# A change to a kernel

A Trainium2 kernel in Tile for eight cores. Each change is traced through the code before it is run; then its result is given, and at the end why.

## The inputs

From the reference program:

~~~python
kernel_name = 'mk_cond_seq_d1_seqx_r4_ce6ba9'
~~~

The reference program's inputs, by name, type and shape, before any split over the cores:

~~~text
x: bfloat16 [8, 256, 256]
cond_1024: bfloat16 [8, 256]
L0_cond_w_qkv: bfloat16 [256, 768]
L0_cond_b_qkv: bfloat16 [768]
L0_cond_w_proj: bfloat16 [256, 256]
L0_cond_b_proj: bfloat16 [256]
L0_cond_w_ada: bfloat16 [256, 1536]
L0_cond_b_ada: bfloat16 [1536]
L0_cond_w1: bfloat16 [256, 1024]
L0_cond_b1: bfloat16 [1024]
L0_cond_w2: bfloat16 [1024, 256]
L0_cond_b2: bfloat16 [256]
~~~

## The kernel

This version passes the check below.

~~~python
from contextlib import ExitStack
import concourse.bass as bass
from concourse import mybir
from concourse.kernels.custom_comms.operand import get_peer_info
from concourse.libnrt import PhysicalAddress
from concourse.masks import make_identity
F32 = mybir.dt.float32
BF16 = mybir.dt.bfloat16
ALU = mybir.AluOpType
ACT = mybir.ActivationFunctionType
AX = mybir.AxisListType
def input_shard_spec():
    return {
        "x": (("core_a", "core_b", "hbm"), None, None),
        "cond_1024": (("core_a", "core_b", "hbm"), None),
    }
def kernel(tc, ins, outs):
    nc = tc.nc
    x = ins["x"]
    cond = ins["cond_1024"]
    w_qkv, b_qkv = ins["L0_cond_w_qkv"], ins["L0_cond_b_qkv"]
    w_proj, b_proj = ins["L0_cond_w_proj"], ins["L0_cond_b_proj"]
    w_ada, b_ada = ins["L0_cond_w_ada"], ins["L0_cond_b_ada"]
    w1, b1 = ins["L0_cond_w1"], ins["L0_cond_b1"]
    w2, b2 = ins["L0_cond_w2"], ins["L0_cond_b2"]
    out = outs[0]
    EPS = 1e-6
    C, H, D, FF = 256, 16, 16, 1024
    mm = nc.tensor.matmul
    with (
        tc.sbuf_pool(name="const", bufs=1) as cp,
        tc.sbuf_pool(name="work", bufs=1) as wp,
        tc.sbuf_pool(name="pt", bufs=8) as ptp,
        tc.psum_pool(name="ps_s", bufs=3) as psS,
        tc.psum_pool(name="ps_m", bufs=1) as psM,
        tc.manual_schedule(),
        ExitStack() as stack,
    ):
        xt = cp.tile([128, 2, C], BF16, name="xt")
        ct = cp.tile([128, 2], BF16, name="ct")
        wa = [cp.tile([128, 2, n], BF16, name=f"wa{i}") for i, n in enumerate((512, 256, 512, 256))]
        wa_off = (0, 512, 768, 1280)
        wq = cp.tile([128, 2, 768], BF16, name="wq")
        wpr = cp.tile([128, 2, C], BF16, name="wpr")
        w1t = cp.tile([128, 2, FF], BF16, name="w1t")
        w2t = cp.tile([128, 8, C], BF16, name="w2t")
        ba = cp.tile([128, 128], BF16, name="ba")
        bq = cp.tile([128, 128], BF16, name="bq")
        b1t = cp.tile([128, 128], BF16, name="b1t")
        bp = cp.tile([128, C], BF16, name="bp")
        b2t = cp.tile([128, C], BF16, name="b2t")
        ones = cp.tile([128, 128], BF16, name="ones")
        zer = cp.tile([128, 512], BF16, name="zer")
        ident = cp.tile([128, 128], BF16, name="ident")
        mhalf = cp.tile([128, 2], F32, name="mhalf")
        pmask = cp.tile([128, 2], F32, name="pmask")
        vaug = wp.tile([128, 2, H, D + 1], BF16, name="vaug")
        st = [wp.tile([128, 9], F32, name=f"st{i}") for i in range(4)]
        tp0 = psS.tile([128, 2, 512], F32, name="tp0", tag="s")
        k0 = psS.tile([128, 2, 512], F32, name="k0", tag="s")
        tp1 = psS.tile([128, 2, 512], F32, name="tp1", tag="s")
        pm = [psM.tile([128, 512], F32, name=f"pm{i}") for i in range(2)]
        wada_v = w_ada.rearrange("(p j) n -> p j n", j=2)
        def load_wa(i):
            nc.sync.dma_start(out=wa[i][:], in_=wada_v[:, :, wa_off[i] : wa_off[i] + wa[i].shape[2]])
        def row(ap):
            return ap.rearrange("(o n) -> o n", o=1)
        def rows(ap):
            return ap.rearrange("(c p) -> c p", p=128)
        def pick(c, n=128):
            return ident[:, c : c + 1].broadcast_to([128, n])
        res = [wp.tile([128, C], BF16, name=f"resb{j}") for j in range(2)]
        every = [wp.tile([128, 8, C], BF16, name=f"every{j}") for j in range(2)]
        out_v = out.rearrange("b (p j) c -> p j b c", j=2)
        BODY = (mybir.EngineType.PE, mybir.EngineType.Activation, mybir.EngineType.DVE, mybir.EngineType.Pool)
        ENGINES = (mybir.EngineType.Pool, mybir.EngineType.SP)
        NARM = 256
        def send(j):
            for arm in tc.SwitchCoreId(ENGINES, n=NARM):
                rank = arm.logical % 8
                chip = [PhysicalAddress(arm.pa.node_id, arm.pa.rid, pnc) for pnc in range(8)]
                root = next(pa for pa in chip if pa.to_logical() % 8 == 0)
                masks = {pa.to_logical() % 8: get_peer_info(pa, root).peer_dma_mask for pa in chip}
                if j == 0 and rank == 0:
                    coll.wait_entry_barrier(synchronizes=[])
                if rank == 0:
                    nc.sync.dma_start(out=out_v[:, j, 0, :], in_=res[j][:])
                    coll.wait_inc(coll.sems[j], sum(masks[r].bit_count() for r in range(1, 8)), acquire=[every[j][:, 1:, :]])
                    nc.sync.dma_start(out=out_v[:, j, 1:, :], in_=every[j][:, 1:, :])
                else:
                    coll.remote_dma(
                        every[j][:, rank, :],
                        res[j][:],
                        remote_sem=coll.sems[j],
                        pid=root.pnc,
                        routing_id=root.rid,
                        dma_engine_mask=masks[rank],
                    )
        nc.vector.memzero(bq[:])
        nc.vector.memzero(ba[:])
        nc.sync.dma_start(out=xt[:], in_=x[0].rearrange("(p j) c -> p j c", j=2))
        nc.scalar.dma_start(out=ct[:], in_=cond[0].rearrange("(p j) -> p j", j=2))
        load_wa(0)
        nc.sync.dma_start(out=wq[:], in_=w_qkv.rearrange("(k p) n -> p k n", p=128))
        nc.vector.memzero(zer[:])
        nc.gpsimd.dma_start(out=ba[0:12, :], in_=rows(b_ada))
        nc.gpsimd.dma_start(out=bq[0:6, :], in_=rows(b_qkv))
        make_identity(nc, ident[:])
        nc.vector.memset(mhalf[:], -0.5)
        for i in range(4):
            nc.vector.memset(st[i][:, 6:8], 0.0)
            nc.vector.memset(st[i][:, 8:9], C * EPS)
        nc.vector.memset(ones[:], 1.0)
        nc.vector.memzero(bp[:])
        nc.vector.memzero(b1t[:])
        nc.vector.memzero(b2t[:])
        nc.vector.memset(vaug[:, :, :, D : D + 1], 1.0)
        for i in (2, 1, 3):
            load_wa(i)
        nc.sync.dma_start(out=wpr[:], in_=w_proj.rearrange("(k p) n -> p k n", p=128))
        nc.sync.dma_start(out=bp[0:1, :], in_=row(b_proj))
        nc.sync.dma_start(out=w2t[:], in_=w2.rearrange("(k p) n -> p k n", p=128))
        nc.sync.dma_start(out=b2t[0:1, :], in_=row(b2))
        nc.sync.dma_start(out=b1t[0:8, :], in_=rows(b1))
        nc.sync.dma_start(out=w1t[:], in_=w1.rearrange("(k p) n -> p k n", p=128))
        def dummy(n, ps):
            for _ in range(n):
                mm(ps, zer[:, 0:128], zer[:], start=True, stop=True)
        dummy(7, pm[1][:])
        touched = {}
        def bank(tile, b, inst):
            for o in touched.get((tile, 1 - b), ()):
                if o.ins.engine == inst.ins.engine:
                    continue
                tc.declare_no_dep(inst.ins, o.ins, reason="other PSUM bank of the tile")
            touched.setdefault((tile, b), []).append(inst)
            return inst
        coll = stack.enter_context(tc.collective(replica_groups=[list(range(8))], shared_outs=[every[0][:], every[1][:]], sems=2))
        en = wp.tile([128, 2], F32, name="en")
        sc = wp.tile([128, 2], BF16, name="sc")
        mv1 = wp.tile([128, 2, 2], F32, name="mv1")
        rs1 = wp.tile([128, 2], F32, name="rs1")
        xc = wp.tile([128, 2, C], BF16, name="xc")
        nc.scalar.activation(en[:], ct[:], ACT.Exp, scale=-1.0)
        for j in range(2):
            nc.vector.bn_stats(st[j][:, 0:6], xt[:, j, :])
        nc.vector.tensor_scalar(en[:], en[:], 1.0, None, ALU.add)
        for j in range(2):
            nc.vector.bn_aggr(mv1[:, j, :], st[j][:])
        nc.vector.reciprocal(en[:], en[:])
        nc.gpsimd.tensor_tensor(rs1[:], mv1[:, :, 1], mhalf[:], ALU.pow)
        nc.vector.tensor_tensor(sc[:], ct[:], en[:], ALU.mult)
        for j in range(2):
            nc.vector.tensor_scalar(xc[:, j, :], xt[:, j, :], mv1[:, j, 0:1], None, ALU.subtract)
        idv = ident[:].rearrange("p (s e d) -> p s e d", s=4, e=2)
        for e in range(2):
            nc.vector.tensor_reduce(pmask[:, e : e + 1], idv[:, :, e, :], AX.XY, ALU.add)
        def mod_mm(i, c0, ps, main):
            if not main:
                mm(ps, ba[:], ident[:, c0 : c0 + 4], start=True, stop=False, skip_group_check=True)
                return
            for col in range(4):
                for j in range(2):
                    mm(ps[:, col : col + 1], wa[i][:, j, col * 128 : (col + 1) * 128], sc[:, j : j + 1], start=False, stop=(j == 1), skip_group_check=True)
        def mod_evac(ps, name):
            m = wp.tile([128, 4], F32, name=name)
            nc.vector.tensor_copy(m[:, 0:2], ps[:, 0:2])
            nc.vector.tensor_scalar(m[:, 2:4], ps[:, 2:4], 1.0, None, ALU.add)
            return m
        def gate_mm(i, c0, ps, first):
            for b in range(2):
                mm(ps[:, b * 128 : (b + 1) * 128], pick(c0 + b), ba[:], start=(first and b == 0), stop=False, skip_group_check=True)
            for j in range(2):
                mm(ps, sc[:, j : j + 1].broadcast_to([128, 128]), wa[i][:, j, :], start=False, stop=(j == 1), skip_group_check=True)
        q0 = [pm[0][:, 0:128], tp1[:, 0, 128:256]]
        k1, q1 = pm[1][:, 0:256], pm[1][:, 256:512]
        def acc(ps, lhs, rhs, stop):
            return mm(ps, lhs, rhs, start=False, stop=stop, skip_group_check=True)
        def preset(ps, t, n, start):
            return mm(ps, bq[:], pick(t, n), start=start, stop=False, skip_group_check=True)
        mod_mm(0, 0, pm[1][:, 0:4], False)
        mod_mm(0, 0, pm[1][:, 0:4], True)
        for kc in range(2):
            bank("k0", kc, preset(k0[:, kc, 0:128], 2, 128, True))
        preset(q0[0], 0, 128, True)
        diag = wp.tile([128, 2, 128], BF16, name="diag")
        hT = wp.tile([128, 2, 256], BF16, name="hT")
        for j, tp in enumerate((tp0, tp1)):
            if j == 1:
                mod1 = mod_evac(pm[1][:, 0:4], "mod1")
            nc.vector.tensor_scalar(diag[:, j, :], ident[:], rs1[:, j : j + 1], None, ALU.mult)
            for cc in range(2):
                bank(f"tp{j}", cc, mm(tp[:, cc, 0:128], xc[:, j, cc * 128 : (cc + 1) * 128], diag[:, j, :], start=True, stop=True))
        for j, tp in enumerate((tp0, tp1)):
            js = slice(j * 128, (j + 1) * 128)
            bank(f"tp{j}", 0, nc.vector.tensor_scalar(hT[:, 0, js], tp[:, 0, 0:128], mod1[:, 2:3], mod1[:, 0:1], ALU.mult, ALU.add))
            bank(f"tp{j}", 1, nc.scalar.activation(hT[:, 1, js], tp[:, 1, 0:128], ACT.Identity, bias=mod1[:, 1:2], scale=mod1[:, 3:4]))
        preset(k1, 3, 256, True)
        preset(q1, 1, 256, False)
        qT = wp.tile([128, 2, 256], BF16, name="qT")
        kTm = wp.tile([128, 2, 2, 256], BF16, name="kTm")
        def w_k(t, k):
            return wq[:, k, 256 + t * 128 : 384 + t * 128]
        def w_q(t, k):
            return wq[:, k, t * 128 : (t + 1) * 128]
        for j in range(2):
            js = slice(j * 128, (j + 1) * 128)
            if j == 1:
                bank("tp1", 0, preset(q0[1], 0, 128, True))
            for k in range(2):
                bank("k0", j, acc(k0[:, j, 0:128], w_k(0, k), hT[:, k, js], k == 1))
            for k in range(2):
                m = acc(q0[j], w_q(0, k), hT[:, k, js], k == 1)
                if j == 1:
                    bank("tp1", 0, m)
        for k in range(2):
            acc(k1, w_k(1, k), hT[:, k, :], k == 1)
        for k in range(2):
            acc(q1, w_q(1, k), hT[:, k, :], k == 1)
        def k_evac(out, ps, n):
            return nc.vector.tensor_tensor(out, ps.unsqueeze(1).broadcast_to([128, 2, n]), pmask[:].unsqueeze(2).broadcast_to([128, 2, n]), ALU.mult)
        bank("k0", 0, k_evac(kTm[:, 0, :, 0:128], k0[:, 0, 0:128], 128))
        nc.scalar.copy(qT[:, 0, 0:128], q0[0])
        bank("k0", 1, k_evac(kTm[:, 0, :, 128:256], k0[:, 1, 0:128], 128))
        bank("tp1", 0, nc.vector.tensor_copy(qT[:, 0, 128:256], q0[1]))
        pts = {}
        def scores(j, t):
            ss = [psS.tile([128, 2, 2, 2, 128], F32, name="s", tag="s") for _ in range(2)]
            for kc in range(2):
                for e in range(2):
                    for a in range(4):
                        lo = 32 * a
                        mm(
                            ss[a // 2][:, a % 2, e, kc, :],
                            kTm[lo : lo + 32, t, e, kc * 128 : (kc + 1) * 128],
                            qT[lo : lo + 32, t, j * 128 : (j + 1) * 128],
                            start=True,
                            stop=True,
                            tile_position=(lo, 0),
                        )
            for half in range(2):
                pt = ptp.tile([128, 2, 2, 2, 128], BF16, name="pt")
                if (j, t, half) == (1, 1, 1):
                    for a in range(2):
                        nc.scalar.activation(pt[:, a], ss[half][:, a], ACT.Exp, scale=0.25)
                else:
                    nc.scalar.activation(pt[:], ss[half][:], ACT.Exp, scale=0.25)
                pts[(j, t, half)] = pt
        rz = wp.tile([128, 2, 2, 8, 1], F32, name="rz")
        attn = [wp.tile([128, 2, 8, D], BF16, name=f"attn{j}") for j in range(2)]
        attnT = [wp.tile([128, 2, 128], BF16, name=f"attnT{j}") for j in range(2)]
        def av_slot(j, t):
            return pm[(t + j) % 2][:, 0:136].rearrange("p (h d) -> p h d", h=8)
        def values(j, t, half):
            av = av_slot(j, t)
            pt = pts[(j, t, half)]
            for a in range(2):
                for e in range(2):
                    hh = 2 * (2 * half + a) + e
                    for kc in range(2):
                        mm(av[:, hh, :], pt[:, a, e, kc, :], vaug[:, kc, 8 * t + hh, :], start=(kc == 0), stop=(kc == 1))
        def recip(j, t):
            av = av_slot(j, t)
            nc.vector.reciprocal(rz[:, j, t], av[:, :, D : D + 1])
        def scale_av(j, t):
            av = av_slot(j, t)
            nc.vector.tensor_tensor(attn[j][:, t, :, :], av[:, :, 0:D], rz[:, j, t].broadcast_to([128, 8, D]), ALU.mult)
        def normalize(j, t):
            recip(j, t)
            scale_av(j, t)
        def attn_T(j, t, b):
            tpa = pm[b][:, 192:256].bitcast(BF16)
            nc.tensor.transpose(tpa, attn[j][:, t, :, :].rearrange("p h d -> p (h d)"), ident[:])
            nc.vector.tensor_copy(attnT[j][:, t, :], tpa)
        hT2 = [wp.tile([128, 2, 128], BF16, name=f"hT2{j}") for j in range(2)]
        ge = [wp.tile([128, 8, 128], BF16, name=f"ge{j}") for j in range(2)]
        diag2 = wp.tile([128, 2, 128], BF16, name="diag2")
        xc2 = wp.tile([128, 2, C], BF16, name="xc2")
        hps = {}
        def rstd(out, var):
            nc.gpsimd.tensor_tensor(out, var, mhalf[:, 0:1], ALU.pow)
        def hp_alloc(j):
            hps[j] = psS.tile([128, 8, 128], F32, name="hp", tag="s")
        def mlp1_bias(j, hf):
            cs = slice(4 * hf, 4 * hf + 4)
            pk = ident[:, cs].unsqueeze(2).broadcast_to([128, 4, 128])
            bank(f"hp{j}", hf, mm(hps[j][:, cs, :], b1t[:], pk, start=True, stop=False, skip_group_check=True))
        def mlp1(j, lo, hi):
            for k in range(2):
                for c in range(lo, hi):
                    bank(f"hp{j}", c // 4, mm(hps[j][:, c, :], w1t[:, k, c * 128 : (c + 1) * 128], hT2[j][:, k, :], start=False, stop=(k == 1), skip_group_check=True))
        def gelu(j, hf):
            bank(f"hp{j}", hf, nc.scalar.activation(ge[j][:, 4 * hf : 4 * hf + 4, :], hps[j][:, 4 * hf : 4 * hf + 4, :], ACT.Gelu_apprx_tanh))
        g12 = wp.tile([128, 2, C], F32, name="g12")
        g1, g2 = g12[:, 0, :], g12[:, 1, :]
        wpg = wp.tile([128, 2, C], BF16, name="wpg")
        bpg = wp.tile([128, C], BF16, name="bpg")
        w2g = wp.tile([128, 8, C], BF16, name="w2g")
        b2g = wp.tile([128, C], BF16, name="b2g")
        scores(0, 0)
        k_evac(kTm[:, 1], k1, 256)
        nc.vector.tensor_copy(qT[:, 1, :], q1)
        for kc in range(2):
            ps = pm[0][:, kc * 256 : (kc + 1) * 256]
            for b in range(2):
                mm(ps[:, b * 128 : (b + 1) * 128], pick(4 + b), bq[:], start=(kc == 0 and b == 0), stop=False, skip_group_check=True)
            for k in range(2):
                mm(ps, hT[:, k, kc * 128 : (kc + 1) * 128], wq[:, k, 512:768], start=False, stop=(k == 1), skip_group_check=True)
        nc.vector.tensor_copy(vaug[:, :, :, 0:D], pm[0][:].rearrange("p (k h d) -> p k h d", k=2, h=H))
        gate_mm(1, 4, pm[1][:, 0:256], True)
        nc.vector.tensor_copy(g1, pm[1][:, 0:256])
        nc.vector.tensor_tensor(bpg[:], bp[:], g1, ALU.mult)
        scores(0, 1)
        dummy(2, pm[0][:])
        gate_mm(3, 10, pm[1][:, 256:512], True)
        nc.vector.tensor_copy(g2, pm[1][:, 256:512])
        nc.vector.tensor_tensor(b2g[:], b2t[:], g2, ALU.mult)
        g1b, g2b = (g.unsqueeze(1).broadcast_to([128, 2, C]) for g in (g1, g2))
        def fold_w2(eng, q):
            eng.tensor_tensor(w2g[:, 2 * q : 2 * q + 2, :], w2t[:, 2 * q : 2 * q + 2, :], g2b, ALU.mult)
        nc.gpsimd.tensor_tensor(wpg[:], wpr[:], g1b, ALU.mult)
        for q in range(3):
            fold_w2(nc.gpsimd, q)
        mod_mm(2, 6, pm[0][:, 480:484], False)
        mod_mm(2, 6, pm[0][:, 480:484], True)
        values(0, 0, 0)
        values(0, 0, 1)
        normalize(0, 0)
        mod2 = mod_evac(pm[0][:, 480:484], "mod2")
        scores(1, 0)
        values(0, 1, 0)
        attn_T(0, 0, 0)
        values(0, 1, 1)
        normalize(0, 1)
        r0 = pm[0][:, 256:512]
        x1 = wp.tile([128, C], F32, name="x1")
        for t in range(2):
            mm(r0, attnT[0][:, t, :], wpg[:, t, :], start=(t == 0), stop=(t == 1), skip_group_check=True)
            if t == 0:
                mm(r0, ones[:], bpg[:], start=False, stop=False, skip_group_check=True)
                attn_T(0, 1, 1)
                scores(1, 1)
        nc.vector.tensor_tensor(x1[:], r0, xt[:, 0, :], ALU.add)
        ls0_mv = wp.tile([128, 2], F32, name="ls0_mv")
        ls0_rs = wp.tile([128, 1], F32, name="ls0_rs")
        values(1, 0, 0)
        values(1, 0, 1)
        recip(1, 0)
        nc.vector.bn_stats(st[2][:, 0:6], x1[:])
        scale_av(1, 0)
        nc.vector.bn_aggr(ls0_mv[:], st[2][:])
        rstd(ls0_rs[:], ls0_mv[:, 1:2])
        nc.vector.tensor_scalar(xc2[:, 0, :], x1[:], ls0_mv[:, 0:1], None, ALU.subtract)
        fin = psS.tile([128, 2, 512], F32, name="fin", tag="s")
        r1 = fin[:, 0, 0:256]
        m0 = fin[:, 1, 0:256]
        bank("fin", 0, mm(r1, ident[:], xt[:, 1, :], start=True, stop=False, skip_group_check=True))
        bank("fin", 0, mm(r1, ones[:], bpg[:], start=False, stop=False, skip_group_check=True))
        dummy(1, pm[0][:])
        hp_alloc(0)
        mlp1_bias(0, 0)
        values(1, 1, 0)
        attn_T(1, 0, 1)
        mlp1_bias(0, 1)
        nc.vector.tensor_scalar(diag2[:, 0, :], ident[:], ls0_rs[:], None, ALU.mult)
        gwarm = wp.tile([128, 1], BF16, name="gwarm")
        nc.scalar.activation(gwarm[:], mhalf[:, 0:1], ACT.Gelu_apprx_tanh)
        values(1, 1, 1)
        bank("fin", 0, mm(r1, attnT[1][:, 0, :], wpg[:, 0, :], start=False, stop=False, skip_group_check=True))
        recip(1, 1)
        scale_av(1, 1)
        tq0 = [pm[1][:, 256:384], fin[:, 1, 256:384]]
        mm(tq0[0], xc2[:, 0, 0:128], diag2[:, 0, :], start=True, stop=True)
        bank("fin", 1, mm(tq0[1], xc2[:, 0, 128:256], diag2[:, 0, :], start=True, stop=True))
        def hT2_dve(j, src):
            return nc.vector.tensor_scalar(hT2[j][:, 0, :], src, mod2[:, 2:3], mod2[:, 0:1], ALU.mult, ALU.add)
        def hT2_act(j, src):
            return nc.scalar.activation(hT2[j][:, 1, :], src, ACT.Identity, bias=mod2[:, 1:2], scale=mod2[:, 3:4])
        bank("fin", 1, hT2_act(0, tq0[1]))
        rzf = rz[:].rearrange("p j t h o -> p (j t h o)")
        bad = wp.tile([128, 2, 32], BF16, name="bad")
        nbad = wp.tile([1, 1], mybir.dt.int32, name="nbad")
        nc.gpsimd.tensor_scalar(bad[:, 0, :], rzf, 2.0**-80, None, ALU.is_lt)
        nc.gpsimd.tensor_scalar(bad[:, 1, :], rzf, 2.0**40, None, ALU.is_gt)
        fold_w2(nc.gpsimd, 3)
        hT2_dve(0, tq0[0])
        hp_alloc(1)
        mlp1_bias(1, 0)
        attn_T(1, 1, 0)
        mlp1_bias(1, 1)
        mm(pm[1][0:1, 400:464], ones[:, 0:1], bad[:].rearrange("p b h -> p (b h)"), start=True, stop=True)
        nc.vector.tensor_reduce(nbad[:], pm[1][0:1, 400:464], AX.X, ALU.max)
        bank("fin", 0, mm(r1, attnT[1][:, 1, :], wpg[:, 1, :], start=False, stop=True, skip_group_check=True))
        def safe_attention():
            sm = wp.tile([128, 4, 256], F32, name="sm")
            pb = wp.tile([128, 4, 256], BF16, name="pb")
            pT = wp.tile([128, 8, 128], BF16, name="pT")
            mx = wp.tile([128, 4], F32, name="mx")
            sc4 = hps[0][:].rearrange("p (h x) q -> p h (x q)", h=4)
            for j in range(2):
                for t in range(2):
                    for half in range(2):
                        for a in range(2):
                            lo = 32 * (2 * half + a)
                            for e in range(2):
                                mm(
                                    sc4[:, 2 * a + e, :],
                                    qT[lo : lo + 32, t, j * 128 : (j + 1) * 128],
                                    kTm[lo : lo + 32, t, e, :],
                                    start=True,
                                    stop=True,
                                    tile_position=(lo, 0),
                                )
                        nc.vector.tensor_reduce(mx[:], sc4, AX.X, ALU.max)
                        nc.vector.tensor_tensor(sm[:], sc4, mx[:].unsqueeze(2).broadcast_to([128, 4, 256]), ALU.subtract)
                        nc.scalar.activation(pb[:], sm[:], ACT.Exp, scale=0.25)
                        tpp = pm[0][:].bitcast(BF16).rearrange("p (h q) -> p h q", h=8)
                        for h in range(4):
                            for kc in range(2):
                                nc.tensor.transpose(tpp[:, 2 * h + kc, :], pb[:, h, kc * 128 : (kc + 1) * 128], ident[:])
                        nc.vector.tensor_copy(pT[:], tpp)
                        av = pm[1][:, 0:68].rearrange("p (h d) -> p h d", h=4)
                        for h in range(4):
                            for kc in range(2):
                                mm(av[:, h, :], pT[:, 2 * h + kc, :], vaug[:, kc, 8 * t + 4 * half + h, :], start=(kc == 0), stop=(kc == 1))
                        rq = rz[:, j, t, 4 * half : 4 * half + 4, :]
                        nc.vector.reciprocal(rq, av[:, :, D : D + 1])
                        nc.vector.tensor_tensor(attn[j][:, t, 4 * half : 4 * half + 4, :], av[:, :, 0:D], rq.broadcast_to([128, 4, D]), ALU.mult)
                    attn_T(j, t, t)
            r0 = pm[1][:, 256:512]
            mm(r0, ones[:], bpg[:], start=True, stop=False, skip_group_check=True)
            for t in range(2):
                mm(r0, attnT[0][:, t, :], wpg[:, t, :], start=False, stop=(t == 1), skip_group_check=True)
            nc.vector.tensor_tensor(x1[:], r0, xt[:, 0, :], ALU.add)
            nc.vector.bn_stats(st[2][:, 0:6], x1[:])
            nc.vector.bn_aggr(ls0_mv[:], st[2][:])
            rstd(ls0_rs[:], ls0_mv[:, 1:2])
            nc.vector.tensor_scalar(xc2[:, 0, :], x1[:], ls0_mv[:, 0:1], None, ALU.subtract)
            nc.vector.tensor_scalar(diag2[:, 0, :], ident[:], ls0_rs[:], None, ALU.mult)
            for cc in range(2):
                mm(pm[cc][:, 256:384], xc2[:, 0, cc * 128 : (cc + 1) * 128], diag2[:, 0, :], start=True, stop=True)
            hT2_dve(0, pm[0][:, 256:384])
            hT2_act(0, pm[1][:, 256:384])
            mlp1_bias(0, 0)
            mlp1_bias(0, 1)
            mlp1(0, 0, 4)
            mlp1(0, 4, 8)
            gelu(0, 0)
            gelu(0, 1)
            mlp2_bias(0, m0, True)
            mm(r1, ident[:], xt[:, 1, :], start=True, stop=False, skip_group_check=True)
            mm(r1, ones[:], bpg[:], start=False, stop=False, skip_group_check=True)
            for t in range(2):
                mm(r1, attnT[1][:, t, :], wpg[:, t, :], start=False, stop=(t == 1), skip_group_check=True)
            nc.vector.bn_stats(st[3][:, 0:6], r1)
            nc.vector.bn_aggr(ls1_mv[:], st[3][:])
            rstd(ls1_rs[:], ls1_mv[:, 1:2])
            nc.vector.tensor_scalar(xc2[:, 1, :], r1, ls1_mv[:, 0:1], None, ALU.subtract)
        def mlp2_bias(j, r, start):
            bank("fin", 1 - j, mm(r, ones[:], b2g[:], start=start, stop=False, skip_group_check=True))
        def mlp2(j, r, lo, hi):
            for c in range(lo, hi):
                bank("fin", 1 - j, mm(r, ge[j][:, c, :], w2g[:, c, :], start=False, stop=(c == 7), skip_group_check=True))
        ls1_mv = wp.tile([128, 2], F32, name="ls1_mv")
        ls1_rs = wp.tile([128, 1], F32, name="ls1_rs")
        bank("fin", 0, nc.vector.bn_stats(st[3][:, 0:6], r1))
        nc.vector.bn_aggr(ls1_mv[:], st[3][:])
        rstd(ls1_rs[:], ls1_mv[:, 1:2])
        bank("fin", 0, nc.vector.tensor_scalar(xc2[:, 1, :], r1, ls1_mv[:, 0:1], None, ALU.subtract))
        mlp1(0, 0, 4)
        gelu(0, 0)
        mlp2_bias(0, m0, True)
        mlp1(0, 4, 8)
        gelu(0, 1)
        unsafe = nc.values_load(nbad[:], engines=BODY, min_val=0, max_val=128, skip_runtime_bounds_check_because="a sum of 128 zeros and ones")
        with tc.If(unsafe != 0, preferred_fallthrough_block=False, label="unsafe"):
            safe_attention()
        nc.vector.tensor_scalar(diag2[:, 1, :], ident[:], ls1_rs[:], None, ALU.mult)
        for cc in range(2):
            mm(pm[cc][:, 0:128], xc2[:, 1, cc * 128 : (cc + 1) * 128], diag2[:, 1, :], start=True, stop=True)
        mlp2(0, m0, 0, 5)
        hT2_dve(1, pm[0][:, 0:128])
        hT2_act(1, pm[1][:, 0:128])
        mlp1(1, 0, 4)
        gelu(1, 0)
        mlp1(1, 4, 8)
        mlp2(0, m0, 5, 8)
        bank("fin", 1, nc.vector.tensor_tensor(res[0][:], m0, x1[:], ALU.add))
        send(0)
        mlp2_bias(1, r1, False)
        gelu(1, 1)
        mlp2(1, r1, 0, 4)
        mlp2(1, r1, 4, 8)
        bank("fin", 0, nc.vector.tensor_copy(res[1][:], r1))
        send(1)
~~~

## The check

Each version is built for the chip and then run in the instruction-level simulator with its race detector on. The run must end, and the outputs must be finite and agree with the reference within bounds. A version can fail by a data race, a semaphore race, a deadlock, NaN or inf, wrong values, a read of memory that it has not written, or a refusal by the build. The simulator fills memory that was never written with NaN and refuses most reads of bytes that still belong to an earlier tile. Tile gives a tile its slot at its first write; tiles of one tag take their slots in the order in which the code first writes them, while other ready work may be reordered; a deadlock over slots is found when the kernel is built. The race detector takes semaphore waits and drains, with what follows from them, as order. Queue order serves between TensorE's matmuls and transposes, except in the row-tile case below; on another engine it does not order a compute instruction's write after an earlier compute instruction's read, whatever the distance. It also counts as data races, when nothing orders them, two engines on one PSUM bank and 32-partition quadrant, reads included; two matmuls from different row tiles of one tiling mode into one bank and quadrant; and two Pool instructions in which different Q7 cores both read or both write the same 16 partitions, the cores being counted from each operand's start partition. A wait on an engine's compute instruction covers its earlier compute instructions. Most reads of SBUF or PSUM bytes last written under another tensor's name are refused, padding included.

## Change 1, to the kernel above

~~~diff
--- before.py
+++ after.py
@@ -250,7 +250,7 @@
         attn = [wp.tile([128, 2, 8, D], BF16, name=f"attn{j}") for j in range(2)]
         attnT = [wp.tile([128, 2, 128], BF16, name=f"attnT{j}") for j in range(2)]
         def av_slot(j, t):
-            return pm[(t + j) % 2][:, 0:136].rearrange("p (h d) -> p h d", h=8)
+            return pm[max(j, t)][:, 0:136].rearrange("p (h d) -> p h d", h=8)
         def values(j, t, half):
             av = av_slot(j, t)
             pt = pts[(j, t, half)]
@@ -268,27 +268,34 @@
         def normalize(j, t):
             recip(j, t)
             scale_av(j, t)
-        def attn_T(j, t, b):
-            tpa = pm[b][:, 192:256].bitcast(BF16)
-            nc.tensor.transpose(tpa, attn[j][:, t, :, :].rearrange("p h d -> p (h d)"), ident[:])
+        def attn_T(j, t, slot, in_bank=lambda i: i):
+            tpa = slot.bitcast(BF16)
+            in_bank(nc.tensor.transpose(tpa, attn[j][:, t, :, :].rearrange("p h d -> p (h d)"), ident[:]))
             nc.vector.tensor_copy(attnT[j][:, t, :], tpa)
         hT2 = [wp.tile([128, 2, 128], BF16, name=f"hT2{j}") for j in range(2)]
         ge = [wp.tile([128, 8, 128], BF16, name=f"ge{j}") for j in range(2)]
         diag2 = wp.tile([128, 2, 128], BF16, name="diag2")
         xc2 = wp.tile([128, 2, C], BF16, name="xc2")
         hps = {}
-        def rstd(out, var):
-            nc.gpsimd.tensor_tensor(out, var, mhalf[:, 0:1], ALU.pow)
         def hp_alloc(j):
             hps[j] = psS.tile([128, 8, 128], F32, name="hp", tag="s")
         def mlp1_bias(j, hf):
             cs = slice(4 * hf, 4 * hf + 4)
             pk = ident[:, cs].unsqueeze(2).broadcast_to([128, 4, 128])
             bank(f"hp{j}", hf, mm(hps[j][:, cs, :], b1t[:], pk, start=True, stop=False, skip_group_check=True))
-        def mlp1(j, lo, hi):
-            for k in range(2):
+        def mlp1(j, lo, hi, ks=(0, 1)):
+            for k in ks:
                 for c in range(lo, hi):
-                    bank(f"hp{j}", c // 4, mm(hps[j][:, c, :], w1t[:, k, c * 128 : (c + 1) * 128], hT2[j][:, k, :], start=False, stop=(k == 1), skip_group_check=True))
+                    bank(f"hp{j}", c // 4, mm(hps[j][:, c, :], w1t[:, k, c * 128 : (c + 1) * 128], hT2[j][:, k, :], start=False, stop=(k == ks[-1]), skip_group_check=True))
+        def mlp2_bias(j, r):
+            i = mm(r, ones[:], b2g[:], start=False, stop=False, skip_group_check=True)
+            if j == 1:
+                bank("fin", 0, i)
+        def mlp2(j, r, lo, hi):
+            for c in range(lo, hi):
+                i = mm(r, ge[j][:, c, :], w2g[:, c, :], start=False, stop=(c == 7), skip_group_check=True)
+                if j == 1:
+                    bank("fin", 0, i)
         def gelu(j, hf):
             bank(f"hp{j}", hf, nc.scalar.activation(ge[j][:, 4 * hf : 4 * hf + 4, :], hps[j][:, 4 * hf : 4 * hf + 4, :], ACT.Gelu_apprx_tanh))
         g12 = wp.tile([128, 2, C], F32, name="g12")
@@ -329,68 +336,87 @@
         mod2 = mod_evac(pm[0][:, 480:484], "mod2")
         scores(1, 0)
         values(0, 1, 0)
-        attn_T(0, 0, 0)
+        attn_T(0, 0, pm[0][:, 192:256])
         values(0, 1, 1)
         normalize(0, 1)
         r0 = pm[0][:, 256:512]
-        x1 = wp.tile([128, C], F32, name="x1")
-        for t in range(2):
-            mm(r0, attnT[0][:, t, :], wpg[:, t, :], start=(t == 0), stop=(t == 1), skip_group_check=True)
-            if t == 0:
-                mm(r0, ones[:], bpg[:], start=False, stop=False, skip_group_check=True)
-                attn_T(0, 1, 1)
-                scores(1, 1)
-        nc.vector.tensor_tensor(x1[:], r0, xt[:, 0, :], ALU.add)
-        ls0_mv = wp.tile([128, 2], F32, name="ls0_mv")
-        ls0_rs = wp.tile([128, 1], F32, name="ls0_rs")
-        values(1, 0, 0)
-        values(1, 0, 1)
-        recip(1, 0)
-        nc.vector.bn_stats(st[2][:, 0:6], x1[:])
-        scale_av(1, 0)
-        nc.vector.bn_aggr(ls0_mv[:], st[2][:])
-        rstd(ls0_rs[:], ls0_mv[:, 1:2])
-        nc.vector.tensor_scalar(xc2[:, 0, :], x1[:], ls0_mv[:, 0:1], None, ALU.subtract)
-        fin = psS.tile([128, 2, 512], F32, name="fin", tag="s")
-        r1 = fin[:, 0, 0:256]
-        m0 = fin[:, 1, 0:256]
-        bank("fin", 0, mm(r1, ident[:], xt[:, 1, :], start=True, stop=False, skip_group_check=True))
-        bank("fin", 0, mm(r1, ones[:], bpg[:], start=False, stop=False, skip_group_check=True))
-        dummy(1, pm[0][:])
-        hp_alloc(0)
-        mlp1_bias(0, 0)
-        values(1, 1, 0)
-        attn_T(1, 0, 1)
-        mlp1_bias(0, 1)
-        nc.vector.tensor_scalar(diag2[:, 0, :], ident[:], ls0_rs[:], None, ALU.mult)
-        gwarm = wp.tile([128, 1], BF16, name="gwarm")
-        nc.scalar.activation(gwarm[:], mhalf[:, 0:1], ACT.Gelu_apprx_tanh)
-        values(1, 1, 1)
-        bank("fin", 0, mm(r1, attnT[1][:, 0, :], wpg[:, 0, :], start=False, stop=False, skip_group_check=True))
-        recip(1, 1)
-        scale_av(1, 1)
-        tq0 = [pm[1][:, 256:384], fin[:, 1, 256:384]]
-        mm(tq0[0], xc2[:, 0, 0:128], diag2[:, 0, :], start=True, stop=True)
-        bank("fin", 1, mm(tq0[1], xc2[:, 0, 128:256], diag2[:, 0, :], start=True, stop=True))
+        def residual(r, j, in_bank=lambda i: i):
+            in_bank(mm(r, ident[:], xt[:, j, :], start=True, stop=False, skip_group_check=True))
+            in_bank(mm(r, ones[:], bpg[:], start=False, stop=False, skip_group_check=True))
+        def proj(r, j, t, in_bank=lambda i: i):
+            in_bank(mm(r, attnT[j][:, t, :], wpg[:, t, :], start=False, stop=(t == 1), skip_group_check=True))
+        def in_fin(b):
+            return lambda i: bank("fin", b, i)
+        residual(r0, 0)
+        proj(r0, 0, 0)
+        attn_T(0, 1, pm[1][:, 192:256])
+        scores(1, 1)
+        proj(r0, 0, 1)
+        ls_mv = [wp.tile([128, 2], F32, name=f"ls{j}_mv") for j in range(2)]
+        ls_rs = [wp.tile([128, 1], F32, name=f"ls{j}_rs") for j in range(2)]
+        def stats(j, r):
+            return nc.vector.bn_stats(st[2 + j][:, 0:6], r)
+        def mean_var(j):
+            nc.vector.bn_aggr(ls_mv[j][:], st[2 + j][:])
+        def rstd(j):
+            nc.gpsimd.tensor_tensor(ls_rs[j][:], ls_mv[j][:, 1:2], mhalf[:, 0:1], ALU.pow)
+        def center(j, r):
+            return nc.vector.tensor_scalar(xc2[:, j, :], r, ls_mv[j][:, 0:1], None, ALU.subtract)
+        def diag_std(j):
+            nc.vector.tensor_scalar(diag2[:, j, :], ident[:], ls_rs[j][:], None, ALU.mult)
+        def ln2_T(j, cc, ps):
+            return mm(ps, xc2[:, j, cc * 128 : (cc + 1) * 128], diag2[:, j, :], start=True, stop=True)
         def hT2_dve(j, src):
             return nc.vector.tensor_scalar(hT2[j][:, 0, :], src, mod2[:, 2:3], mod2[:, 0:1], ALU.mult, ALU.add)
         def hT2_act(j, src):
             return nc.scalar.activation(hT2[j][:, 1, :], src, ACT.Identity, bias=mod2[:, 1:2], scale=mod2[:, 3:4])
-        bank("fin", 1, hT2_act(0, tq0[1]))
+        values(1, 0, 0)
+        values(1, 0, 1)
+        stats(0, r0)
+        recip(1, 0)
+        mean_var(0)
+        rstd(0)
+        scale_av(1, 0)
+        center(0, r0)
+        fin = psS.tile([128, 2, 512], F32, name="fin", tag="s")
+        r1 = fin[:, 0, 0:256]
+        residual(r1, 1, in_fin(0))
+        in_fin(1)(mm(fin[:, 1, :], zer[:, 0:128], zer[:], start=True, stop=True))
+        hp_alloc(0)
+        mlp1_bias(0, 0)
+        values(1, 1, 0)
+        diag_std(0)
+        attn_T(1, 0, fin[:, 1, 384:448], in_fin(1))
+        tq0 = [fin[:, 1, 0:128], hps[0][:, 4, :]]
+        in_fin(1)(ln2_T(0, 0, tq0[0]))
+        bank("hp0", 1, ln2_T(0, 1, tq0[1]))
+        hT2_act(0, tq0[1])
+        gwarm = wp.tile([128, 1], BF16, name="gwarm")
+        nc.scalar.activation(gwarm[:], mhalf[:, 0:1], ACT.Gelu_apprx_tanh)
+        values(1, 1, 1)
+        recip(1, 1)
+        scale_av(1, 1)
+        in_fin(1)(hT2_dve(0, tq0[0]))
+        proj(r1, 1, 0, in_fin(0))
+        hp_alloc(1)
+        mlp1_bias(1, 0)
+        mlp1_bias(0, 1)
         rzf = rz[:].rearrange("p j t h o -> p (j t h o)")
         bad = wp.tile([128, 2, 32], BF16, name="bad")
         nbad = wp.tile([1, 1], mybir.dt.int32, name="nbad")
         nc.gpsimd.tensor_scalar(bad[:, 0, :], rzf, 2.0**-80, None, ALU.is_lt)
         nc.gpsimd.tensor_scalar(bad[:, 1, :], rzf, 2.0**40, None, ALU.is_gt)
         fold_w2(nc.gpsimd, 3)
-        hT2_dve(0, tq0[0])
-        hp_alloc(1)
-        mlp1_bias(1, 0)
-        attn_T(1, 1, 0)
-        mlp1_bias(1, 1)
+        attn_T(1, 1, fin[:, 1, 448:512], in_fin(1))
+        mlp1(0, 0, 4, (1,))
         mm(pm[1][0:1, 400:464], ones[:, 0:1], bad[:].rearrange("p b h -> p (b h)"), start=True, stop=True)
         nc.vector.tensor_reduce(nbad[:], pm[1][0:1, 400:464], AX.X, ALU.max)
-        bank("fin", 0, mm(r1, attnT[1][:, 1, :], wpg[:, 1, :], start=False, stop=True, skip_group_check=True))
+        proj(r1, 1, 1, in_fin(0))
+        mlp1(0, 0, 4, (0,))
+        gelu(0, 0)
+        mlp1(0, 4, 8, (1, 0))
+        gelu(0, 1)
+        mlp2_bias(0, r0)
         def safe_attention():
             sm = wp.tile([128, 4, 256], F32, name="sm")
             pb = wp.tile([128, 4, 256], BF16, name="pb")
@@ -414,7 +440,7 @@
                         nc.vector.tensor_reduce(mx[:], sc4, AX.X, ALU.max)
                         nc.vector.tensor_tensor(sm[:], sc4, mx[:].unsqueeze(2).broadcast_to([128, 4, 256]), ALU.subtract)
                         nc.scalar.activation(pb[:], sm[:], ACT.Exp, scale=0.25)
-                        tpp = pm[0][:].bitcast(BF16).rearrange("p (h q) -> p h q", h=8)
+                        tpp = fin[:, 1, :].bitcast(BF16).rearrange("p (h q) -> p h q", h=8)
                         for h in range(4):
                             for kc in range(2):
                                 nc.tensor.transpose(tpp[:, 2 * h + kc, :], pb[:, h, kc * 128 : (kc + 1) * 128], ident[:])
@@ -426,70 +452,50 @@
                         rq = rz[:, j, t, 4 * half : 4 * half + 4, :]
                         nc.vector.reciprocal(rq, av[:, :, D : D + 1])
                         nc.vector.tensor_tensor(attn[j][:, t, 4 * half : 4 * half + 4, :], av[:, :, 0:D], rq.broadcast_to([128, 4, D]), ALU.mult)
-                    attn_T(j, t, t)
-            r0 = pm[1][:, 256:512]
-            mm(r0, ones[:], bpg[:], start=True, stop=False, skip_group_check=True)
-            for t in range(2):
-                mm(r0, attnT[0][:, t, :], wpg[:, t, :], start=False, stop=(t == 1), skip_group_check=True)
-            nc.vector.tensor_tensor(x1[:], r0, xt[:, 0, :], ALU.add)
-            nc.vector.bn_stats(st[2][:, 0:6], x1[:])
-            nc.vector.bn_aggr(ls0_mv[:], st[2][:])
-            rstd(ls0_rs[:], ls0_mv[:, 1:2])
-            nc.vector.tensor_scalar(xc2[:, 0, :], x1[:], ls0_mv[:, 0:1], None, ALU.subtract)
-            nc.vector.tensor_scalar(diag2[:, 0, :], ident[:], ls0_rs[:], None, ALU.mult)
+                    attn_T(j, t, pm[1][:, 192:256])
+            for j, r in enumerate((r0, r1)):
+                residual(r, j)
+                for t in range(2):
+                    proj(r, j, t)
+                stats(j, r)
+                mean_var(j)
+            rstd(0)
+            center(0, r0)
+            diag_std(0)
+            tq = [pm[1][:, 256:384], fin[:, 1, 256:384]]
             for cc in range(2):
-                mm(pm[cc][:, 256:384], xc2[:, 0, cc * 128 : (cc + 1) * 128], diag2[:, 0, :], start=True, stop=True)
-            hT2_dve(0, pm[0][:, 256:384])
-            hT2_act(0, pm[1][:, 256:384])
-            mlp1_bias(0, 0)
-            mlp1_bias(0, 1)
-            mlp1(0, 0, 4)
-            mlp1(0, 4, 8)
-            gelu(0, 0)
-            gelu(0, 1)
-            mlp2_bias(0, m0, True)
-            mm(r1, ident[:], xt[:, 1, :], start=True, stop=False, skip_group_check=True)
-            mm(r1, ones[:], bpg[:], start=False, stop=False, skip_group_check=True)
-            for t in range(2):
-                mm(r1, attnT[1][:, t, :], wpg[:, t, :], start=False, stop=(t == 1), skip_group_check=True)
-            nc.vector.bn_stats(st[3][:, 0:6], r1)
-            nc.vector.bn_aggr(ls1_mv[:], st[3][:])
-            rstd(ls1_rs[:], ls1_mv[:, 1:2])
-            nc.vector.tensor_scalar(xc2[:, 1, :], r1, ls1_mv[:, 0:1], None, ALU.subtract)
-        def mlp2_bias(j, r, start):
-            bank("fin", 1 - j, mm(r, ones[:], b2g[:], start=start, stop=False, skip_group_check=True))
-        def mlp2(j, r, lo, hi):
-            for c in range(lo, hi):
-                bank("fin", 1 - j, mm(r, ge[j][:, c, :], w2g[:, c, :], start=False, stop=(c == 7), skip_group_check=True))
-        ls1_mv = wp.tile([128, 2], F32, name="ls1_mv")
-        ls1_rs = wp.tile([128, 1], F32, name="ls1_rs")
-        bank("fin", 0, nc.vector.bn_stats(st[3][:, 0:6], r1))
-        nc.vector.bn_aggr(ls1_mv[:], st[3][:])
-        rstd(ls1_rs[:], ls1_mv[:, 1:2])
-        bank("fin", 0, nc.vector.tensor_scalar(xc2[:, 1, :], r1, ls1_mv[:, 0:1], None, ALU.subtract))
-        mlp1(0, 0, 4)
-        gelu(0, 0)
-        mlp2_bias(0, m0, True)
-        mlp1(0, 4, 8)
-        gelu(0, 1)
+                ln2_T(0, cc, tq[cc])
+            hT2_dve(0, tq[0])
+            hT2_act(0, tq[1])
+            for hf in range(2):
+                mlp1_bias(0, hf)
+                mlp1(0, 4 * hf, 4 * hf + 4)
+                gelu(0, hf)
+            mlp2_bias(0, r0)
+        in_fin(0)(stats(1, r1))
+        mean_var(1)
         unsafe = nc.values_load(nbad[:], engines=BODY, min_val=0, max_val=128, skip_runtime_bounds_check_because="a sum of 128 zeros and ones")
         with tc.If(unsafe != 0, preferred_fallthrough_block=False, label="unsafe"):
             safe_attention()
-        nc.vector.tensor_scalar(diag2[:, 1, :], ident[:], ls1_rs[:], None, ALU.mult)
-        for cc in range(2):
-            mm(pm[cc][:, 0:128], xc2[:, 1, cc * 128 : (cc + 1) * 128], diag2[:, 1, :], start=True, stop=True)
-        mlp2(0, m0, 0, 5)
-        hT2_dve(1, pm[0][:, 0:128])
-        hT2_act(1, pm[1][:, 0:128])
+        rstd(1)
+        in_fin(0)(center(1, r1))
+        diag_std(1)
+        tq1 = [pm[1][:, 0:128], fin[:, 1, 0:128]]
+        mlp2(0, r0, 0, 3)
+        ln2_T(1, 0, tq1[0])
+        ln2_T(1, 1, tq1[1])
+        hT2_dve(1, tq1[0])
+        hT2_act(1, tq1[1])
+        mlp2(0, r0, 3, 8)
+        mlp1_bias(1, 1)
+        nc.vector.tensor_copy(res[0][:], r0)
+        send(0)
         mlp1(1, 0, 4)
         gelu(1, 0)
         mlp1(1, 4, 8)
-        mlp2(0, m0, 5, 8)
-        bank("fin", 1, nc.vector.tensor_tensor(res[0][:], m0, x1[:], ALU.add))
-        send(0)
-        mlp2_bias(1, r1, False)
+        mlp2_bias(1, r1)
         gelu(1, 1)
         mlp2(1, r1, 0, 4)
         mlp2(1, r1, 4, 8)
-        bank("fin", 0, nc.vector.tensor_copy(res[1][:], r1))
+        in_fin(0)(nc.vector.tensor_copy(res[1][:], r1))
         send(1)
~~~

### Trace

1. Hunks, in order.
 - `av_slot` goes from `pm[(t + j) % 2]` to `pm[max(j, t)]`, columns 0:136.
 - `attn_T` takes a PSUM slice and an optional bank wrapper. `rstd` moves. `mlp1` gains `ks`. `mlp2_bias` and `mlp2` move up, always use `start=False`, and are banked only for j = 1.
 - The main block drops `x1` and `m0`. The batch-half 0 residual stays in `r0 = pm[0][:, 256:512]`, seeded by `residual`. LN2 transposes go to `fin[:, 1, 0:128]` and `hps[0][:, 4, :]`, attention transposes to `fin[:, 1, 384:512]`. `dummy(1, pm[0][:])` becomes a zero matmul into `fin[:, 1, :]`.
 - `mlp1(0)`, `gelu(0)` and `mlp2_bias(0, r0)` move ahead of `stats(1, r1)`.
 - `safe_attention` uses fin bank 1 for `tpp`, and rebuilds r0 and r1.
 - The tail: `rstd(1)` and `center(1, r1)` follow the If, `tq1` is pm[1] and fin bank 1, `mlp1_bias(1, 1)` is late, and `res[0]` is a copy of r0.

2. Does r0 survive in pm[0] from `residual(r0, 0)` to `res[0]`? The Trainium skill's PSUM page says a `first_mm` matmul clears the bits of its whole bank, so any later `start=True` in pm[0] would make the next `mlp2` overwrite the sum.
 - `max(j, t)` gives pm[0] for (0,0) only; (0,1), (1,0) and (1,1) give pm[1].
 - `attn_T(0, 1, pm[1][:, 192:256])`, the `bad` sum at `pm[1][0:1, 400:464]` and `tq1[0]` all sit in pm[1]. The old dummy into pm[0] is gone.
 - In the branch, `av`, `attn_T` and `tq[0]` use pm[1], and `tpp` uses fin bank 1.
 No start lands in pm[0] after the seed except the branch's own `residual(r0)`, after which `proj` and `mlp2_bias(0, r0)` run again. The sum is x + bpg + proj + b2g + mlp2, which is what `x1 + m0` was.

3. Is anything in pm[0] still needed when the seed clears it? `mod_evac(pm[0][:, 480:484], "mod2")`, `normalize(0, 0)` and the copy in `attn_T(0, 0, pm[0][:, 192:256])` are all earlier in code and carry no `bank` exemption. The tile dependency makes the PE seed follow those DVE reads.

4. Can `mlp2_bias(0, r0)` alter r0 before LN2 has read it? `stats(0, r0)` and `center(0, r0)` precede it in code, pm[0] instructions are never passed to `bank`, so the write-after-read wait stands. The same holds for `proj(r0, 0, 1)` before `stats(0, r0)`.

5. pm[1] columns 0:136 now serve three heads groups in succession.
 - (0,1): `normalize(0, 1)` reads before `values(1, 0, 0)` writes in code.
 - (1,0): `recip(1, 0)` and `scale_av(1, 0)` come before `values(1, 1, 0)`.
 - (1,1): `scale_av(1, 1)` comes before the `bad` matmul.
 Each is an ordinary tracked hazard on one tile. For a cycle, `scale_av(1, 0)` would have to wait on something behind `values(1, 1, 0)`; between `values(1, 0, 1)` and it DVE holds only `stats(0, r0)`, `recip(1, 0)` and `mean_var(0)`, all fed by earlier PE work.

6. Slots of tag "s", three of them: tp0, k0, tp1, eight score tiles, then fin, hp0, hp1. fin is first written by `residual(r1, 1, in_fin(0))`, hp0 by `mlp1_bias(0, 0)`, hp1 by `mlp1_bias(1, 0)`, in that order. They need three score tiles released by exps, the last being (1,1,1). On ACT every exp is ahead of `hT2_act(0, tq0[1])`, so no exp waits behind an hp0 user. The slot chain is acyclic.

7. fin bank 1. Sequence: zero matmul, transpose (1,0) to 384:448, its DVE copy, `ln2_T(0, 0)` to 0:128, `hT2_dve`, transpose (1,1) to 448:512, its copy. Could `bank` remove a needed wait? It exempts only the other bank's recorded instructions on other engines. The two copies are not recorded, hence keep every wait; `hT2_dve` is recorded under bank 1, so the second transpose still waits for it. A 64-column fp32 slice bitcast is 128 bf16, full and contiguous, so the pair-writing rule for 2-byte transposes in the PSUM page gives every element its own address.

8. What pairs does `bank("fin", ...)` actually free? `proj(r1, 1, 0)`, `proj(r1, 1, 1)` and `mlp2(1, ...)` against `hT2_dve(0, ...)`: the first read attnT, ge and weights, the second writes hT2[0], so no data is shared. `stats(1, r1)` and `center(1, r1)` against PE work in bank 1: `center(1)` writes xc2[:, 1] while `ln2_T(0, 0)` read xc2[:, 0], disjoint. `ln2_T(1, 1, tq1[1])` is unbanked and therefore waits fully.

9. hp0 bank 1 doubles as `tq0[1]`. Chunk 4 starts at byte 2048, so it is bank 1. `ln2_T` writes it with start, `hT2_act` (unrecorded) reads it, then `mlp1_bias(0, 1)` restarts the whole bank. The wait of that bias on the ACT read is same-bank and stays. Bank 0's bias bits are not cleared by a start in bank 1, so `mlp1(0, 0, 4, (1,))` and then `(0,)` accumulate on it.

10. Order of the k halves: `(1,)` needs hT2[0][:, 1] from ACT, `(0,)` needs `hT2_dve`; both are written earlier in code, and neither is recorded under `hp0`. `gelu(0, 0)` follows both halves, `gelu(0, 1)` follows k = 1, 0. An early `stop=True` has no effect on hardware by the same PSUM page.

11. hp1: `mlp1_bias(1, 0)` starts bank 0 and the late `mlp1_bias(1, 1)` starts bank 1 before `mlp1(1, 4, 8)`. Nothing reads bank 1 between.

12. The branch: `ls_mv[1]` is recomputed inside through `mean_var(j)` for both j, and `rstd(1)` follows the If in both paths. `residual(r1)` restarts fin bank 0. Within one `half`, score tiles for a = 0 and 1 fall in hp0 banks 0 and 1, so those two row tiles do not share a bank. Inside it, `mlp1_bias(0, 1)` is exempted only from gelus of bank 0. No stale buffer remains.

13. New operands: bn_stats and tensor_scalar on r0 take one PSUM input on DVE, with the scalar in SBUF. Pool touches only ls_mv, mhalf and rz, in SBUF. `in_bank(nc.tensor.transpose(...))` needs a returned instruction; that builder's return is not printed, a small residue of doubt. `rstd`, `mlp2_bias`, `residual` and `stats` are all defined before they are called.

14. r1 at the tail: bank 0 was started only by `residual(r1)`; `ln2_T(1, 1)` starts bank 1. So `mlp2_bias(1, r1)` adds onto the residual after `center(1, r1)`, whose same-bank wait stands, and `res[1]` is read after `mlp2(1, r1, 4, 8)`.

15. Weighing: no fault was found. The riskiest new access is r0 living in pm[0] across the rest of the kernel, closed by `return pm[max(j, t)][:, 0:136]` with every later transpose and `ln2_T` sent elsewhere. Next is the reuse of hp0 bank 1, closed by `hT2_act(0, tq0[1])` standing unbanked before `mlp1_bias(0, 1)`. The forecast is a pass.

Verdict before the run: it passes the check (chance of passing: 84 in 100).

### Result

The version passed the check.

## Why change 1 passed

A near version failed with a data race:

~~~text
concourse.bass_interp.WorkerRaceCondition: Worker process crashed during simulation: 1 (exit code 1), 2 (exit code 1), 3 (exit code 1), 4 (exit code 1), 5 (exit code 1), 6 (exit code 1), 7 (exit code 1), 8 (exit code 1)
Worker 1 raised bass_rust.RaceCondition: Single-core race (core 0)
READ(attnT1_261) without proper synchronization with prior op WRITE(attnT1_261) which is DVE instruction #63, but this READ is only synchronized with DVE instructions through #62.
Prior Instruction I-516 : DVE TensorCopy wait:S[PE_88]>=210 out=[dt.bfloat16@attnT1_261_set+128:[[256, 128], [1, 128]]] in=[dt.bfloat16@fin_473_set+1920:[[2048, 128], [1, 128]]]  update:S[DVE_88]++1 layer=timed_kernel
[cut]
~~~

From that version to this one:

~~~diff
--- before.py
+++ after.py
@@ -272,5 +272,5 @@
             tpa = slot.bitcast(BF16)
             in_bank(nc.tensor.transpose(tpa, attn[j][:, t, :, :].rearrange("p h d -> p (h d)"), ident[:]))
-            in_bank(nc.vector.tensor_copy(attnT[j][:, t, :], tpa))
+            nc.vector.tensor_copy(attnT[j][:, t, :], tpa)
         hT2 = [wp.tile([128, 2, 128], BF16, name=f"hT2{j}") for j in range(2)]
         ge = [wp.tile([128, 8, 128], BF16, name=f"ge{j}") for j in range(2)]
@@ -391,5 +391,5 @@
         in_fin(1)(ln2_T(0, 0, tq0[0]))
         bank("hp0", 1, ln2_T(0, 1, tq0[1]))
-        bank("hp0", 1, hT2_act(0, tq0[1]))
+        hT2_act(0, tq0[1])
         gwarm = wp.tile([128, 1], BF16, name="gwarm")
         nc.scalar.activation(gwarm[:], mhalf[:, 0:1], ACT.Gelu_apprx_tanh)
@@ -484,7 +484,7 @@
         mlp2(0, r0, 0, 3)
         ln2_T(1, 0, tq1[0])
-        in_fin(1)(ln2_T(1, 1, tq1[1]))
+        ln2_T(1, 1, tq1[1])
         hT2_dve(1, tq1[0])
-        in_fin(1)(hT2_act(1, tq1[1]))
+        hT2_act(1, tq1[1])
         mlp2(0, r0, 3, 8)
         mlp1_bias(1, 1)
~~~

The place most likely to break is the `bank` exemption. `bank` calls `tc.declare_no_dep` between an instruction in one PSUM bank of a tile and every recorded instruction of the other bank on a different engine. It removes the whole dependency of that pair, so it is only sound where neither writes other data that the other uses, or where another wait already orders the two.

In the near version the copy in `attn_T` was recorded too: `in_bank(nc.vector.tensor_copy(attnT[j][:, t, :], tpa))` under fin bank 1. That copy writes `attnT[1]`. `proj(r1, 1, t, in_fin(0))` reads `attnT[1]` and is recorded under fin bank 0 on TensorE, so its true read-after-write edge on the SBUF tile was dropped. The message shows it: the writer is the DVE TensorCopy from `fin_473` into `attnT1_261`, instruction #63, and the reader is ordered only through #62. Its source offset 1920, counted in bf16 elements, is fp32 column 448 of fin's bank 1, and its output offset 128 is t = 1, so it is the copy of `attn_T(1, 1, fin[:, 1, 448:512], in_fin(1))`; the read of that slice on the main path is `proj(r1, 1, 1, in_fin(0))`.

In the passing version the copy stands bare, `nc.vector.tensor_copy(attnT[j][:, t, :], tpa)`, so no exemption reaches it. The bare `hT2_act(0, tq0[1])` likewise keeps the dependency of `mlp1(0, 0, 4, (1,))`, recorded under hp0 bank 0, on `hT2[0][:, 1, :]`, and the bare `ln2_T(1, 1, tq1[1])` keeps its dependency on `xc2[:, 1]` from `center(1, r1)`, recorded under fin bank 0, though in this kernel another wait already orders each of these two pairs. The rule comes from the code and the message.

On a chip. No chip run of this version is shown, and a pass in the simulator leaves that open.

The trace in hindsight. The deciding step is 7, "The two copies are not recorded, hence keep every wait", with step 8 pairing the recorded instructions. Step 8 tests the remaining exempt pairs for shared data and finds none in those it lists.

Step 5 is true: its groups (0,1), (1,0), (1,1) match `max(j, t)`. Step 12 quotes no line for its claim on row tiles.

Step 13 rested on an unprinted return value of the transpose builder; the pass settles that it returns an instruction. Its "Pool touches only ls_mv, mhalf and rz" is too narrow: Pool also writes `ls_rs` and `bad` and runs `fold_w2`, all in SBUF, so its conclusion holds.

To carry over. Where a helper exempts a pair of instructions because they use different PSUM banks, check that the pair shares no SBUF operand that one of them writes either, unless another wait already orders the two, since the declaration drops every dependency between the two.
